# Gated mixing, window and causal attention, ternary feed-forward, routed experts

A Trainium2 kernel in raw Bass, and a series of changes to it. Each change is traced through the code, then its result is given.

For each of four batches, a `Fori` loop on every engine runs a gated token mix, a window attention layer, a feed-forward layer with weights rounded to three levels, and a causal attention layer; later blocks route rows to eight experts and combine them. In attention the tensor engine writes query, key and value products into PSUM banks, the scalar engine evacuates projections and applies `Exp`, and the vector engine forms remainders, adds value biases and reduces score maxima. Queries and keys are split into three bf16 parts by the scalar, Pool and vector engines, and the sync engine's DMAs stack these parts into `qs` and `ks`. The negated maxima join the contraction as three extra rows of `qs` against rows of 1.0 in `ks`, and a column of 1.0 in `vaug` yields the row sums. Counting semaphores such as `qk_mm`, `p1_done`, `v_done` and `max_done` order all engines.

## The inputs

The reference program's inputs, by name, type and shape:

~~~text
x: float32 [4, 512, 256, 4]
L0_tok_W0: float32 [512, 256]
L0_tok_W1: float32 [512, 256]
L0_tok_Wo: float32 [256, 512]
L0_attn_Wq: float32 [256, 256]
L0_attn_bq: float32 [256]
L0_attn_Wk: float32 [256, 256]
L0_attn_bk: float32 [256]
L0_attn_Wv: float32 [256, 256]
L0_attn_bv: float32 [256]
L0_attn_Wo: float32 [256, 256]
L0_attn_bo: float32 [256]
L0_ffn_w_gate: float32 [1024, 256]
L0_ffn_w_up: float32 [1024, 256]
L0_ffn_w_down: float32 [256, 1024]
L1_attn_Wq: float32 [256, 256]
L1_attn_bq: float32 [256]
L1_attn_Wk: float32 [256, 256]
L1_attn_bk: float32 [256]
L1_attn_Wv: float32 [256, 256]
L1_attn_bv: float32 [256]
L1_attn_Wo: float32 [256, 256]
L1_attn_bo: float32 [256]
L1_ffn_wg: float32 [256, 8]
L1_ffn_fc1_w: float32 [8, 1024, 256]
L1_ffn_fc1_b: float32 [8, 1024]
L1_ffn_fc2_w: float32 [8, 1024, 256]
L1_ffn_fc2_b: float32 [8, 256]
L1_ffn_ln_gamma: float32 [256]
L1_ffn_ln_beta: float32 [256]
~~~

## The kernel

This version passes the check below. Parts that the changes do not touch are left out, as marked.

~~~python
from contextlib import ExitStack
import concourse.bass as bass
import numpy as np
from concourse import mybir
F32 = mybir.dt.float32
BF16 = mybir.dt.bfloat16
U32 = mybir.dt.uint32
ALU = mybir.AluOpType
ACT = mybir.ActivationFunctionType
AX = mybir.AxisListType
P = 128
B, S, D = 4, 512, 256
N = B * S
KD = D // P
NT = S // P
NTT = N // P
DE = 512
ME = DE // P
H, DH = 16, 16
SLOT = 32
HG = P // SLOT
NG = H // HG
HB = P // DH
NB = H // HB
Q_PARTS = (0, 0, 1, 0, 2, 1)
K_PARTS = (0, 1, 0, 2, 0, 1)
KS = len(Q_PARTS) * DH
KM = KS + 3
HALF_WINDOW = 64
I0 = 1024
MI = I0 // P
E, HE = 8, 1024
MH = HE // P
CAP = 2 * int(1.25 * ((N + E - 1) // E))
CT = CAP // P
ROWS = E * CAP
HC = CAP // 2
EPS_LN = 1e-5
EPS_Q = 1e-5
EPS_GATE = 1.1920929e-07
MAGIC = 1.5 * 2.0 ** 23
MASKED = -1.0e30
C_ID, C_TRI, C_ONE, C_REV, C_IDX, C_END = 0, 128, 256, 384, 512, 640
M_CAUSAL, M_WINDOW, M_END = 0, S, S + 2 * P
WINDOW, CAUSAL = 0, 1
LAG, TURN = 5, 2
def q_range(kind, kt):
    if kind == CAUSAL:
        return kt * P, S
    return max(0, kt * P - HALF_WINDOW), min(S, (kt + 1) * P + HALF_WINDOW)
def k_range(kind, t):
    if kind == CAUSAL:
        return 0, (t + 1) * P
    return max(0, t * P - HALF_WINDOW), min(S, (t + 1) * P + HALF_WINDOW)
def build(nc, xT, w01, wtok, wattn, wo, battn, brow, wq0, wdn, wgate, consts, masks, w1, w2, b1, b2, lnrow, out):
    disp = nc.dram_tensor("dispatched_rows", (ROWS, D), F32, kind="Internal").ap()
    ydram = nc.dram_tensor("expert_rows", (ROWS + P, D), F32, kind="Internal").ap()
    ctx = ExitStack()
    with ctx:
        def sb(name, shape, dt=F32):
            return ctx.enter_context(nc.sbuf_tensor(name, shape, dt))
        def sem(name):
            return ctx.enter_context(nc.semaphore(name))
# ... lines 64 to 80 left out
        res = sb("res", [P, NT, D])
        hT = sb("hT", [P, KD, S])
        att = sb("att", [P, NT, D])
        attT = sb("attT", [P, KD, S])
        lnx = att
        stat = sb("stat", [P, 4, 6])
        mv = sb("mv", [P, NTT, 2])
        rstd = sb("rstd", [P, NTT, 2])
        small = sb("small", [P, 32])
        wsc = sb("wsc", [P, 16])
        neg_half = sb("neg_half", [P, 4])
        ident = cst[:, C_ID:C_ID + P]
        ones = cst[:, C_ONE:C_ONE + P]
        ps = ctx.enter_context(nc.psum_tensor("ps", [P, 8, 512], F32))
        def bank(i):
            return ps[:, i, :]
        for_x, for_tok, for_attn, for_cst = (sem(n) for n in ("for_x", "for_tok", "for_attn", "for_cst"))
        for_ffn = [sem(f"for_ffn_{n}") for n in ("gate", "up", "down")]
        keys_read = sem("keys_read")
        prep = sem("prep")
        prep_act = sem("prep_act")
        prep_pe = sem("prep_pe")
        prep_pool = sem("prep_pool")
        zeroed = sem("zeroed")
        routed = sem("routed")
        route_pe = sem("route_pe")
        route_act = sem("route_act")
        dve_route = sem("dve_route")
        scattered = sem("scattered")
        gathered = sem("gathered")
        pos_first = sem("pos_first")
        stored = sem("stored")
# ... lines 113 to 120 left out
        for l in range(2):
            for n in ("qk_mm", "ev_done", "p1_done", "rest_done", "p2_done", "part_done", "stack_in0", "stack_in1",
                      "nmax_in0", "nmax_in1", "nparts_done", "nrow_done", "v_mm", "v_done", "s_mm", "max_done", "nm_mm",
                      "st_mm", "exp_done", "sel_done", "pv_mm", "ot_done", "ob_mm", "o_done", "oT_mm", "oT_done",
                      "pr_mm", "res_done"):
# ... lines 126 to 141 left out
        def turn_ends(eng, gate, turn, counter, clear=None):
            if clear is not None:
                eng.wait_ge(counter, 4)
                eng.sem_clear(clear)
                eng.sem_inc(gate, 1)
            else:
                eng.sem_inc(counter, 1)
                eng.wait_ge(gate, turn + 1)
        with ExitStack() as c2:
            def sb2(name, shape, dt=F32):
                return c2.enter_context(nc.sbuf_tensor(name, shape, dt))
            relu_g = att[:, :, :].rearrange("p (a t) d -> p a (t d)", a=2)
            hid = sb2("hid", [P, ME, S])
            qs = sb2("qs", [P, H, S], BF16)
            ks = sb2("ks", [P, H, S], BF16)
            proj = sb2("proj", [P, 2, S])
            parts = sb2("parts", [P, 2 * NB, 3, S], BF16)
            vaug = sb2("vaug", [P, NT, H * SLOT])
            nmax = sb2("nmax", [P, 2, HG, NT])
            nrest = sb2("nrest", [P, HG, NT])
            nparts = sb2("nparts", [P, 2, NT, 3 * HG], BF16)
            nrows = sb2("nrows", [3 * HG, 2, S], BF16)
            junk = sb2("junk", [P, 2, S], BF16)
            probs = sb2("probs", [P, 3, HG, S])
            oT = sb2("oT", [P, NG, S])
            rsum = sb2("rsum", [P, NT, H])
            fq = sb2("fq", [P, D])
            fqb = sb2("fqb", [P, 2, D], BF16)
            fqT = sb2("fqT", [P, 2, KD, P], BF16)
            fr = hid[:, 0:2, :].rearrange("p a n -> p (a n)")
            fsq = hid[:, 2:4, :].rearrange("p a n -> p (a n)")
            fh = sb2("fh", [P, I0])
            fq2 = sb2("fq2", [P, I0], BF16)
            fq2T = sb2("fq2T", [P, MI, P], BF16)
            zero_rows = h3[:, NTT - 2:NTT, :]
            wgu_f = [v[:, :, :].rearrange("p g s -> p (g s)").bitcast(F32)[:, 0:KD * I0] for v in (qs, ks)]
            wdn_f = oT[:, :, :].rearrange("p g s -> p (g s)")
            with nc.Block() as block:
                @block.sync
                def _(sp):
                    for n in range(2):
                        sp.dma_start(wgu_f[n], wq0[n]).then_inc(for_ffn[n], 16)
                    sp.dma_start(wdn_f, wdn).then_inc(for_ffn[2], 16)
                    for k in range(KD):
                        sp.dma_start(tokw[:, k, :], w01[:, k, :]).then_inc(for_tok, 16)
# ... lines 187 to 194 left out
                    def stack(l):
                        for blk in range(NB):
                            for part, ready in enumerate(("p1_done", "p2_done", "part_done")):
                                for is_k in range(2):
                                    i = 2 * blk + is_k
                                    sp.wait_ge(bs[f"{ready}{l}"], i + 1)
                                    dst, order = (ks, K_PARTS) if is_k else (qs, Q_PARTS)
                                    for r in range(len(order)):
                                        if order[r] == part:
                                            sp.dma_start(dst[r * DH:(r + 1) * DH, blk * HB:(blk + 1) * HB, :],
                                                         parts[:, i, part, :]).then_inc(bs[f"stack_in{blk}{l}"], 16)
                        for g in range(NG):
                            sp.wait_ge(bs[f"nrow_done{l}"], g + 1)
                            sp.dma_start(qs[KS:KM, g * HG:(g + 1) * HG, :], nrows[:, g % 2, :]
                                         ).then_inc(bs[f"nmax_in{g % 2}{l}"], 16)
                    with sp.Fori(0, B) as b:
# ... lines 211 to 218 left out
                def _(pool):
# ... lines 220 to 222 left out
                    pool.wait_ge(prep_pool, 2)
                    pool.memset(vaug[:, :, :].rearrange("p t (h s) -> p (t h) s", s=SLOT)[:, :, DH:DH + 1],
                                1.0).then_inc(prep_pool, 1)
                    pool.wait_ge(prep_pool, 3)
                    pool.wait_ge(keys_read, 1)
                    pool.memset(ks[KS:KM, :, :], 1.0).then_inc(prep_pool, 1)
                    def second_parts(l):
                        for i in range(2 * NB):
                            pool.wait_ge(bs[f"rest_done{l}"], i + 1)
                            pool.tensor_copy(parts[:, i, 1, :], proj[:, i % 2, :]).then_inc(bs[f"p2_done{l}"], 1)
                    def residual(l, ready, count):
                        for t in range(NT):
                            if ready is not None:
                                pool.wait_ge(bs[ready], count + t)
                            pool.tensor_tensor(res[:, t, :], h[:, t, :], ar[l][:, D:2 * D],
                                               ALU.add).then_inc(bs[f"res_done{l}"], 1)
                    def select(kind, l):
                        for u in range(NG * NT):
                            kt = u % NT
                            lo, hi = q_range(kind, kt)
                            pool.wait_ge(bs[f"exp_done{l}"], 2 * u + 2)
                            cuts = []
                            if kind == CAUSAL:
                                cuts.append((0, P, 0, 1, -1))
                            else:
                                cut = kt * P + HALF_WINDOW - lo
                                cuts.append((0, cut, lo - kt * P + HALF_WINDOW, 1, -1))
                                cuts.append((cut, hi - lo, 0, -1, 1))
                            for i, (a, z, base, step, mult) in enumerate(cuts):
                                part = probs[:, u % 3, :, a:z]
# ... lines 253 to 256 left out
                    def rstds(n, rows):
                        for t in range(rows):
                            pool.wait_ge(bs[f"var_done{n}"], t + 1)
                            pool.tensor_tensor(rstd[:, t, 0:1], mv[:, t, 1:2], neg_half[:, 0:1],
                                               ALU.pow).then_inc(bs[f"rstd_done{n}"], 1)
                    with pool.Fori(0, B) as b:
# ... lines 263 to 269 left out
                        residual(1, "ln_done1", 1)
                        select(CAUSAL, 1)
                        rstds(2, NT)
                        pool.wait_ge(zeroed, 16 * (ROWS // (2 * P) + 1))
# ... lines 274 to 280 left out
                def _(act):
# ... lines 282 to 291 left out
                    def turned(n, l):
                        for t in range(NT):
                            act.wait_ge(bs[f"hT_mm{n}"], t + 1)
                            act.activation(hT[:, :, t * P:(t + 1) * P],
                                           bank(6 + t % 2)[:, 0:KD * P].rearrange("p (k n) -> p k n", k=KD),
                                           ACT.Copy).then_inc(bs[f"hT_done{n}"], 1)
                    def attention(kind, l):
                        for i in range(2 * NB):
                            act.wait_ge(bs[f"qk_mm{l}"], i + 1)
                            if i >= 2:
                                act.wait_ge(bs[f"part_done{l}"], i - 1)
                            kw = dict(bias=ab[l][:, i:i + 1], scale=1.0 if i % 2 else DH ** -0.5)
                            act.activation(proj[:, i % 2, :], bank(i % 4), ACT.Identity,
                                           **kw).then_inc(bs[f"ev_done{l}"], 1)
                            act.activation(parts[:, i, 0, :], bank(i % 4), ACT.Identity,
                                           **kw).then_inc(bs[f"p1_done{l}"], 1)
                        def maxima_rows(g):
                            act.wait_ge(bs[f"nm_mm{l}"], g + 1)
                            if g >= 2:
                                act.wait_ge(bs[f"nmax_in{g % 2}{l}"], 16 * (g // 2))
                            act.activation(nrows[:, g % 2, :], bank(7).bitcast(BF16)[0:3 * HG, 0:S],
                                           ACT.Copy).then_inc(bs[f"nrow_done{l}"], 1)
                        for u in range(NG * NT):
                            g, kt = divmod(u, NT)
                            lo, hi = q_range(kind, kt)
                            if u == 0:
                                maxima_rows(0)
                            if u >= 3:
                                act.wait_ge(bs[f"pv_mm{l}"], u - 2)
                            for half in range(2):
                                v = 2 * u + half
                                pair = 2 * (1 - half)
                                if (v + LAG - TURN) % (2 * NT) == 0 and v < 2 * NT * (NG - 1):
                                    maxima_rows((v + LAG - TURN) // (2 * NT))
                                act.wait_ge(bs[f"st_mm{l}"], v + 1)
                                act.activation(probs[:, u % 3, pair:pair + 2, 0:hi - lo],
                                               ps[:, 2 * (v % 2):2 * (v % 2) + 2, 0:hi - lo],
                                               ACT.Exp).then_inc(bs[f"exp_done{l}"], 1)
                            if kt == 1 and g:
                                act.wait_ge(bs[f"pv_mm{l}"], NT * g)
                                act.activation(oT[:, g - 1, :], bank(6), ACT.Copy).then_inc(bs[f"ot_done{l}"], 1)
                        act.wait_ge(bs[f"pv_mm{l}"], NT * NG)
                        act.activation(oT[:, NG - 1, :], bank(6), ACT.Copy).then_inc(bs[f"ot_done{l}"], 1)
                        for t in range(NT):
                            act.wait_ge(bs[f"oT_mm{l}"], t + 1)
                            act.activation(attT[:, :, t * P:(t + 1) * P],
                                           bank(6 + t % 2)[:, 0:KD * P].rearrange("p (k n) -> p k n", k=KD),
                                           ACT.Copy).then_inc(bs[f"oT_done{l}"], 1)
                    with act.Fori(0, B) as b:
                        for m in range(ME):
                            act.wait_ge(bs["gu_mm"], m + 1)
                            if m >= 2:
# ... lines 344 to 349 left out
                        def gate_squares(t):
# ... lines 351 to 356 left out
                            act.wait_ge(bs["fgu_mm"], t + 1)
                            act.activation(hid[:, 0:2, :], ps[:, 0:2, :],
                                           ACT.Relu).then_inc(bs["act_chain"], 1)
                            act.wait_ge(bs["act_chain"], t + 1)
# ... lines 361 to 373 left out
                        turned(1, 0)
                        attention(CAUSAL, 1)
                        turned(2, 0)
                        act.wait_ge(bs["hT_done2"], NT)
                        turn_ends(act, go[0], b, arrived)
                @block.tensor
                def _(pe):
                    mm = pe.matmul
                    def turn(n, ready):
                        def one(t):
                            pe.wait_ge(bs[ready], t + 1)
                            if t >= 2:
                                pe.wait_ge(bs[f"hT_done{n}"], t - 1)
                            for k in range(KD):
                                ins = pe.transpose(bank(6 + t % 2)[:, k * P:(k + 1) * P],
                                                   h[:, t, k * P:(k + 1) * P], ident)
                            ins.then_inc(bs[f"hT_mm{n}"], 1)
                        return one
                    def attention(kind, l, hT_ready):
                        w = aw[l]
                        pe.wait_ge(bs[hT_ready], NT)
                        def queries_keys(blk):
                            for is_k in range(2):
                                i = 2 * blk + is_k
                                c = (is_k * NB + blk) * P
                                for k in range(KD):
                                    ins = mm(bank(i % 4), w[:, k, c:c + P], hT[:, k, :], start=(k == 0),
                                             stop=(k == KD - 1))
                                ins.then_inc(bs[f"qk_mm{l}"], 1)
                        queries_keys(0)
                        for t in range(NT):
                            if t >= 2:
                                pe.wait_ge(bs[f"v_done{l}"], t - 1)
                            for k in range(KD):
                                ins = mm(bank(4 + t % 2)[:, 0:D], hT[:, k, t * P:(t + 1) * P],
                                         w[:, k, 2 * D:], start=(k == 0), stop=(k == KD - 1))
                            ins.then_inc(bs[f"v_mm{l}"], 1)
                        queries_keys(1)
                        pe.wait_ge(bs[f"v_done{l}"], NT)
                        def scores(g, t, pair):
                            if t == 0 and pair == 0:
                                blk = g * HG // HB
                                pe.wait_ge(bs[f"stack_in{blk}{l}"], 16 * 2 * len(Q_PARTS))
                            lo, hi = k_range(kind, t)
                            for j in (pair, pair + 1):
                                i = g * NT * HG + t * HG + j
                                if i >= 2:
                                    pe.wait_ge(bs[f"max_done{l}"], i - 1)
                                hd = g * HG + j
                                mm(bank(4 + j % 2)[:, 0:hi - lo], qs[0:KS, hd, t * P:(t + 1) * P],
                                   ks[0:KS, hd, lo:hi], start=True, stop=True).then_inc(bs[f"s_mm{l}"], 1)
                        def maxima(g):
                            pe.wait_ge(bs[f"nparts_done{l}"], g + 1)
                            if g:
                                pe.wait_ge(bs[f"nrow_done{l}"], g)
                            for t in range(NT):
                                ins = pe.transpose(bank(7).bitcast(BF16)[0:3 * HG, t * P:(t + 1) * P],
                                                   nparts[:, g % 2, t, :], identb[:, :])
                            ins.then_inc(bs[f"nm_mm{l}"], 1)
                        def scores_T(g, kt, half):
                            u = g * NT + kt
                            v = 2 * u + half
                            pair = 2 * (1 - half)
                            lo, hi = q_range(kind, kt)
                            if kt == 0 and half == 0:
                                pe.wait_ge(bs[f"nmax_in{g % 2}{l}"], 16 * (g // 2 + 1))
                            if v >= 2:
                                pe.wait_ge(bs[f"exp_done{l}"], v - 1)
                            for i in range(2):
                                j = pair + i
                                hd = g * HG + j
                                ins = mm(bank(2 * (v % 2) + i)[:, 0:hi - lo], ks[0:KM, hd, kt * P:(kt + 1) * P],
                                         qs[0:KM, hd, lo:hi], start=True, stop=True)
                            ins.then_inc(bs[f"st_mm{l}"], 1)
                        def values(g, kt):
                            u = g * NT + kt
                            lo, hi = q_range(kind, kt)
                            pe.wait_ge(bs[f"sel_done{l}"], u + 1)
                            if kt == 0 and g:
                                pe.wait_ge(bs[f"ot_done{l}"], g)
                            for j in range(HG):
                                hd = g * HG + j
                                ins = mm(bank(6)[SLOT * j:SLOT * j + SLOT, lo:hi],
                                         vaug[:, kt, hd * SLOT:(hd + 1) * SLOT], probs[:, u % 3, j, 0:hi - lo],
                                         start=(kt == 0), stop=(kt == NT - 1), skip_group_check=True,
                                         tile_position=(0, SLOT * j))
                            ins.then_inc(bs[f"pv_mm{l}"], 1)
# ... lines 461 to 477 left out
                        def heads_back(t):
                            if t == 0:
                                pe.wait_ge(bs[f"ot_done{l}"], NG)
                            if t >= 2:
                                pe.wait_ge(bs[f"o_done{l}"], t - 1)
                            for g in range(NG):
                                ins = pe.transpose(bank(4 + t % 2)[:, g * P:(g + 1) * P],
                                                   oT[:, g, t * P:(t + 1) * P], ident)
                            ins.then_inc(bs[f"ob_mm{l}"], 1)
                        def heads_turn(t):
                            pe.wait_ge(bs[f"o_done{l}"], t + 1)
                            if t >= 2:
                                pe.wait_ge(bs[f"oT_done{l}"], t - 1)
                            for k in range(KD):
                                ins = pe.transpose(bank(6 + t % 2)[:, k * P:(k + 1) * P],
                                                   att[:, t, k * P:(k + 1) * P], ident)
                            ins.then_inc(bs[f"oT_mm{l}"], 1)
                        def project(t):
                            pe.wait_ge(bs[f"oT_done{l}"], t + 1)
                            if t >= 2:
                                pe.wait_ge(bs[f"lns_done{2 * l}"], t - 1)
                            for k in range(KD):
                                ins = mm(bank(t % 2)[:, 0:D], attT[:, k, t * P:(t + 1) * P], awo[l][:, k, :],
                                         start=(k == 0), stop=(k == KD - 1))
                            ins.then_inc(bs[f"pr_mm{l}"], 1)
# ... lines 503 to 510 left out
                    pe.wait_ge(prep, 1)
                    mm(bank(7)[:, 0:4], ones, wsc[:, 0:4], start=True, stop=True).then_inc(prep_pe, 1)
                    pe.wait_ge(for_x, 16 * 2)
                    pe.wait_ge(for_tok, 16 * 3)
                    pe.wait_ge(prep_pool, 4)
                    pe.wait_ge(prep, 2)
                    with pe.Fori(0, B) as b:
                        for m in range(ME):
                            if m >= 2:
                                pe.wait_ge(bs["hid_done"], m - 1)
                            for n in range(2):
                                c = n * DE + m * P
                                for k in range(KD):
                                    ins = mm(bank(2 * (m % 2) + n), tokw[:, k, c:c + P], x_sb[:, k, :],
                                             start=(k == 0), stop=(k == KD - 1))
                            ins.then_inc(bs["gu_mm"], 1)
                        turn0 = turn(0, "h0_done")
                        pe.wait_ge(bs["hid_done"], ME)
                        for t in range(NT + 1):
                            if t < NT:
                                if t >= 2:
                                    pe.wait_ge(bs["h0_done"], t - 1)
                                for m in range(ME):
                                    ins = mm(bank(4 + t % 2)[:, 0:D], hid[:, m, t * P:(t + 1) * P], tokwo[:, m, :],
                                             start=(m == 0), stop=(m == ME - 1))
                                ins.then_inc(bs["h0_mm"], 1)
# ... lines 537 to 540 left out
                        def f_turn(t):
                            pe.wait_ge(bs["fq_done"], t + 1)
                            if t >= 2:
                                pe.wait_ge(bs["fqT_done"], t - 1)
                            for k in range(KD):
                                ins = pe.transpose(bank(6 + t % 2).bitcast(BF16)[:, k * P:(k + 1) * P],
                                                   fqb[:, t % 2, k * P:(k + 1) * P], identb[:, :])
                            ins.then_inc(bs["fq_mm"], 1)
                        def f_up(t):
                            pe.wait_ge(bs["fqT_done"], t + 1)
                            if t:
                                pe.wait_ge(bs["fh_done"], t)
                            else:
                                pe.wait_ge(bs["lns_done0"], NT)
                            for n in range(4):
                                for k in range(KD):
                                    ins = mm(bank(n), fqT[:, t % 2, k, :], qgu[:, k, n * 512:(n + 1) * 512],
                                             start=(k == 0), stop=(k == KD - 1))
                            ins.then_inc(bs["fgu_mm"], 1)
                        def f_turn2(t):
                            pe.wait_ge(bs["fq2_done"], t + 1)
                            if t:
                                pe.wait_ge(bs["fq2T_done"], t)
                            for k in range(MI):
                                ins = pe.transpose(bank(4).bitcast(BF16)[:, k * P:(k + 1) * P],
                                                   fq2[:, k * P:(k + 1) * P], identb[:, :])
                            ins.then_inc(bs["fq2_mm"], 1)
                        def f_down(t):
                            pe.wait_ge(bs["fq2T_done"], t + 1)
                            if t:
                                pe.wait_ge(bs["lns_done1"], t)
                            for k in range(MI):
                                ins = mm(bank(5)[:, 0:D], fq2T[:, k, :], qdn[:, k, :], start=(k == 0),
                                         stop=(k == MI - 1))
                            ins.then_inc(bs["fdn_mm"], 1)
# ... lines 576 to 584 left out
                        for t in range(NT):
                            turn1(t)
                        attention(CAUSAL, 1, "hT_done1")
                        turn2 = turn(2, "ln_done2")
                        for t in range(NT):
                            turn2(t)
                        pe.wait_ge(bs["hT_done2"], NT)
                        for t in range(NT):
                            for k in range(KD):
                                ins = mm(bank(4)[:, t * E:(t + 1) * E], hT[:, k, t * P:(t + 1) * P], gatew[:, k, :],
                                         start=(k == 0), stop=(k == KD - 1))
                        ins.then_inc(bs["lg_mm"], 1)
# ... lines 597 to 599 left out
                def _(dve):
                    done = [0]
                    def link(ins):
                        done[0] += 1
                        ins.then_inc(bs["dve_chain"], 1)
                        dve.wait_ge(bs["dve_chain"], done[0])
# ... lines 606 to 618 left out
                    for n in (1, 0, 2):
                        w = ws[n]
                        q = qgu[:, :, n * I0:(n + 1) * I0] if n < 2 else qdn[:, :, :]
                        link(dve.tensor_scalar(w, w, wsc[:, 8 + n:9 + n], MAGIC, ALU.mult, ALU.add))
                        link(dve.tensor_scalar(w, w, MAGIC + 1.0, MAGIC - 1.0, ALU.min, ALU.max))
# ... lines 624 to 631 left out
                    for l in range(2):
                        ab_q = ab[l][:, :].rearrange("p (b c) -> p b c", c=2)[:, :, 0:1]
                        link(dve.tensor_scalar(ab_q, ab_q, DH ** -0.5, None, ALU.mult))
                    dve.nop().then_inc(prep, 1)
                    dve.sem_clear(bs["dve_chain"])
                    done[0] = 0
                    def ln_sum(n, t, psum, res_in, scale=None):
                        o = lnx[:, t, :]
                        if scale is None:
                            ins = dve.tensor_tensor(o, psum, res_in, ALU.add)
                        else:
                            ins = dve.scalar_tensor_tensor(o, psum, scale, res_in, ALU.mult, ALU.add)
                        ins.then_inc(bs[f"lns_done{n}"], 1)
# ... lines 645 to 649 left out
                    def ln_out(n, t):
                        dve.wait_ge(bs[f"rstd_done{n}"], t + 1)
                        dve.tensor_scalar(h[:, t, :], lnx[:, t, :], mv[:, t, 0:1], rstd[:, t, 0:1], ALU.subtract,
                                          ALU.mult).then_inc(bs[f"ln_done{n}"], 1)
                    def attention(kind, l):
                        def remainders(blk):
                            for i in range(2 * blk, 2 * blk + 2):
                                dve.wait_ge(bs[f"p1_done{l}"], i + 1)
                                dve.tensor_tensor(proj[:, i % 2, :], proj[:, i % 2, :], parts[:, i, 0, :],
                                                  ALU.subtract).then_inc(bs[f"rest_done{l}"], 1)
                            for i in range(2 * blk, 2 * blk + 2):
                                dve.wait_ge(bs[f"p2_done{l}"], i + 1)
                                dve.tensor_tensor(parts[:, i, 2, :], proj[:, i % 2, :], parts[:, i, 1, :],
                                                  ALU.subtract).then_inc(bs[f"part_done{l}"], 1)
                        remainders(0)
                        for t in range(NT):
                            dve.wait_ge(bs[f"v_mm{l}"], t + 1)
                            dve.tensor_tensor(vaug[:, t, :].rearrange("p (h s) -> p h s", s=SLOT)[:, :, 0:DH],
                                              bank(4 + t % 2)[:, 0:D].rearrange("p (h s) -> p h s", s=DH),
                                              ar[l][:, 0:D].rearrange("p (h s) -> p h s", s=DH),
                                              ALU.add).then_inc(bs[f"v_done{l}"], 1)
                        remainders(1)
                        for g in range(NG):
                            for t in range(NT):
                                lo, hi = k_range(kind, t)
                                if kind == CAUSAL:
                                    mask = maskb[:, M_CAUSAL + S - (hi - lo):M_CAUSAL + S]
                                else:
                                    c = M_WINDOW + lo - (t * P - HALF_WINDOW)
                                    mask = maskb[:, c:c + hi - lo]
                                for j in range(HG):
                                    i = g * NT * HG + t * HG + j
                                    dve.wait_ge(bs[f"s_mm{l}"], i + 1)
                                    dve.tensor_tensor_reduce(
                                        out=junk[:, j % 2, 0:hi - lo], in0=bank(4 + j % 2)[:, 0:hi - lo], in1=mask,
                                        scale=-1.0, scalar=3.0e38, op0=ALU.add, op1=ALU.min,
                                        accum_out=nmax[:, g % 2, j, t:t + 1]
                                    ).then_inc(bs[f"max_done{l}"], 1)
                            split_maxima(l, g)
                        for t in range(NT):
                            heads = bank(4 + t % 2).rearrange("p (h s) -> p h s", s=SLOT)
                            dve.wait_ge(bs[f"ob_mm{l}"], t + 1)
                            link(dve.reciprocal(rsum[:, t, :].rearrange("p (h o) -> p h o", o=1),
                                                heads[:, :, DH:DH + 1]))
                            dve.tensor_tensor(att[:, t, :].rearrange("p (h s) -> p h s", s=DH), heads[:, :, 0:DH],
                                              rsum[:, t, :].rearrange("p (h o) -> p h o", o=1).to_broadcast(
                                                  [P, H, DH]), ALU.mult).then_inc(bs[f"o_done{l}"], 1)
                        dve.wait_ge(bs[f"res_done{l}"], NT)
                        for t in range(NT + 1):
                            if t < NT:
# ... lines 700 to 703 left out
                    def split_maxima(l, g):
                        dve.wait_ge(bs[f"max_done{l}"], NT * HG * (g + 1))
                        full = nmax[:, g % 2, :, :]
                        dst = nparts[:, g % 2, :, :].rearrange("p t (c j) -> p j t c", c=3)
# ... lines 708 to 728 left out
                    def hidden(t):
                        c = small[:, 8 * (t % 4):8 * (t % 4) + 8]
                        dve.wait_ge(bs["fsq_done"], t + 1)
                        dve.tensor_tensor(fh[:, :].rearrange("p (a n) -> p a n", a=2),
                                          hid[:, 2:4, :], ps[:, 2:4, :],
                                          ALU.mult).then_inc(bs["fh_done"], 1)
                        dve.wait_ge(bs["fh_done"], t + 1)
# ... lines 736 to 747 left out
                    with dve.Fori(0, B) as b:
# ... lines 749 to 760 left out
                        for t in range(NT):
# ... lines 762 to 767 left out
                            ln_out(1, t)
                        attention(CAUSAL, 1)
                        dve.wait_ge(bs["lg_mm"], 1)
                        dve.tensor_copy(logits[:, bass.ds(b * NT, NT), :],
# ... lines 772 to 776 left out
        with ExitStack() as c3:
            def sb3(name, shape, dt=F32):
                return c3.enter_context(nc.sbuf_tensor(name, shape, dt))
            R = {n: sb3(f"r_{n}", [P, NTT, E]) for n in ("e", "p", "q", "m0", "m1", "t0")}
# ... lines 781 to 802 left out
            with nc.Block() as block:
                def load_weights(eng, e, s, sem_):
                    eng.dma_start(w1s[:, s, :, :], w1[bass.ds(e, 1), :, :, :].rearrange("o p k n -> p (o k) n")
                                  ).then_inc(sem_, 16)
                    eng.dma_start(w2s[:, s, :, :], w2[bass.ds(e, 1), :, :, :].rearrange("o p k n -> p (o k) n")
                                  ).then_inc(sem_, 16)
                    eng.dma_start(b2s[:, s, :], b2[bass.ds(e, 1), :, :].rearrange("o p n -> p (o n)")
                                  ).then_inc(sem_, 16)
                def load_rows(eng, e, s, sem_):
                    eng.dma_start(dx[:, s, :, :], dx_v[bass.ds(e, 1), :, :, :].rearrange("o p t d -> p (o t) d")
                                  ).then_inc(sem_, 16)
# ... lines 814 to 847 left out
                def _(pe):
                    mm = pe.matmul
                    pe.wait_ge(route_pe, 1)
                    mf = mk[:, :, :, :].rearrange("p a b c -> p (a b c)")
                    mm(bank(0)[:, 0:2 * E * NTT], trib[:, 0:P], mf, start=True, stop=True)
                    mm(bank(1)[:, 0:2 * E * NTT], trib[:, P:2 * P], mf, start=True, stop=True).then_inc(route_pe, 1)
                    pe.wait_ge(wa_in, 16 * 6)
                    def turn_rows(s):
                        for t in range(CT):
                            n = s * CT + t
                            if n >= 2:
                                pe.wait_ge(es["xT_done"], n - 1)
                            for k in range(KD):
                                ins = pe.transpose(bank(6 + n % 2)[:, k * P:(k + 1) * P],
                                                   dx[:, s, t, k * P:(k + 1) * P], ident)
                            ins.then_inc(es["xT_mm"], 1)
                    def fc1(s):
                        pe.wait_ge(es["xT_done"], CT * (s + 1))
                        for m in range(MH):
# ... lines 867 to 869 left out
                            for c in range(2):
                                for k in range(KD):
                                    ins = mm(bank(2 * (n % 2) + c)[:, 0:HC], w1s[:, s, k, m * P:(m + 1) * P],
                                             dxT[:, s, k, c * HC:(c + 1) * HC], start=(k == 0), stop=(k == KD - 1))
                            ins.then_inc(es["f1_mm"], 1)
                    def fc2(s):
                        pe.wait_ge(es["silu_done"], MH * (s + 1))
                        for t in range(CT):
                            n = s * CT + t
                            if n >= 2:
                                pe.wait_ge(es["y_done"], n - 1)
                            for m in range(MH):
                                ins = mm(bank(4 + n % 2)[:, 0:D], hTe[:, m, t * P:(t + 1) * P], w2s[:, s, m, :],
                                         start=(m == 0), stop=(m == MH - 1))
                            ins.then_inc(es["f2_mm"], 1)
# ... lines 885 to 915 left out
                    def link(ins):
                        done[0] += 1
                        ins.then_inc(dve_route, 1)
                        dve.wait_ge(dve_route, done[0])
                    def bc(v):
                        return v.rearrange("p (t o) -> p t o", o=1).to_broadcast([P, NTT, E])
# ... lines 922 to 983 left out
                        def evac_rows(s):
                            for t in range(CT):
                                n = s * CT + t
                                dve.wait_ge(es["xT_mm"], n + 1)
                                dve.tensor_copy(dxT[:, s, :, t * P:(t + 1) * P],
                                                bank(6 + n % 2)[:, 0:KD * P].rearrange("p (k n) -> p k n", k=KD)
                                                ).then_inc(es["xT_done"], 1)
                        def evac_out(s):
                            for t in range(CT):
                                n = s * CT + t
                                dve.wait_ge(es["f2_mm"], n + 1)
                                if t == 0 and s:
                                    dve.wait_ge(es["y_out"], 16)
                                dve.tensor_tensor(ysb[:, t, :], bank(4 + n % 2)[:, 0:D], b2s[:, s, :],
                                                  ALU.add).then_inc(es["y_done"], 1)
# ... lines 999 to 1015 left out
                def _(sp):
                    with sp.Fori(0, B) as b:
                        sp.wait_ge(cs["fin_done"], NT)
                        sp.dma_start(outv[bass.ds(b, 1), :, :, :].rearrange("o p t d -> p (o t) d"),
                                     n2).then_inc(cs["out_done"], 16)
                        sp.wait_ge(cs["out_done"], 16)
                        turn_ends(sp, go[2], b, c_arrived, clear=combine_range)
                @block.gpsimd
                def _(pool):
                    def gather(t):
                        for k in range(2):
                            pool.indirect_dma_start(
                                out=y_at[k][:, t, :], out_offset=None, in_=ydram,
                                in_offset=bass.IndirectOffsetOnAxis(ap=pos_turn[:, k, t:t + 1], axis=0)
                            ).then_inc(gathered, 16)
# ... lines 1031 to 1055 left out
                def _(act):
                    with act.Fori(0, B) as b:
                        turn_ends(act, go[2], b, c_arrived)
                @block.tensor
                def _(pe):
                    with pe.Fori(0, B) as b:
                        turn_ends(pe, go[2], b, c_arrived)
# ... lines 1063 to 1065 left out
                    def link(ins):
                        done[0] += 1
                        ins.then_inc(cs["c_chain"], 1)
                        dve.wait_ge(cs["c_chain"], done[0])
                    def moments(n, x):
                        link(dve.bn_stats(stat[:, n % 2, :], x))
                        link(dve.bn_aggr(mv[:, n, :], stat[:, n % 2, :]))
                        dve.tensor_scalar(mv[:, n, 1:2], mv[:, n, 1:2], EPS_LN, None,
                                          ALU.add).then_inc(cs["cvar_done"], 1)
                    with dve.Fori(0, B) as b:
                        def tile(v, t):
                            return v[:, bass.ds(b * NT + t, 1), :].rearrange("p o d -> p (o d)")
# ... lines 1078 to 1106 left out
def kernel(**inputs):
# ... lines 1108 to 1110 left out
    def rows(w):
        return w.reshape(-1, P, w.shape[1]).transpose(1, 0, 2)
    def wide(*vs):
        return np.broadcast_to(np.concatenate(vs)[None], (P, sum(v.size for v in vs)))
    def by_dim(w):
        return w.reshape(-1, NB, HB, DH).swapaxes(2, 3).reshape(w.shape)
# ... lines 1117 to 1153 left out
    aps = [nc.dram_tensor(n, v.shape, mybir.dt.from_np(v.dtype), kind="ExternalInput").ap() for n, v in ins.items()]
    out = nc.dram_tensor("out", (B, S, D), F32, kind="ExternalOutput").ap()
# ... lines 1156 to 1158 left out
~~~

## The check

Each version is built for the chip and then run in the instruction-level simulator with its race detector on. The run must end, and the outputs must be finite and agree with the reference within bounds. A version can fail by a data race (a PSUM bank conflict among them), a semaphore race, a deadlock, NaN or inf, wrong values, a read of memory that it has not written, or a refusal by the build. The simulator fills memory that was never written with NaN and refuses most reads of bytes that still belong to an earlier tile.

## Change 1, to the kernel above

~~~diff
--- before.py
+++ after.py
@@ -94,6 +94,14 @@
         ps = ctx.enter_context(nc.psum_tensor("ps", [P, 8, 512], F32))
         def bank(i):
             return ps[:, i, :]
+        def score_slots(kind):
+            return 2 if kind == CAUSAL else 4
+        def score_slot(kind, j):
+            return bank(4 + j % 2 if kind == CAUSAL else 2 + j % 4)
+        def pair_slot(kind, v, width):
+            if kind == CAUSAL:
+                return ps[:, 2 * (v % 2):2 * (v % 2) + 2, 0:width]
+            return bank(v % 2).rearrange("p (a n) -> p a n", a=2)[:, :, 0:width]
         for_x, for_tok, for_attn, for_cst = (sem(n) for n in ("for_x", "for_tok", "for_attn", "for_cst"))
         for_ffn = [sem(f"for_ffn_{n}") for n in ("gate", "up", "down")]
         keys_read = sem("keys_read")
@@ -168,6 +176,9 @@
             fq = sb2("fq", [P, D])
             fqb = sb2("fqb", [P, 2, D], BF16)
             fqT = sb2("fqT", [P, 2, KD, P], BF16)
+            def junk_slot(kind, j, width):
+                c = 0 if kind == CAUSAL else j // 2 * 2 * P
+                return junk[:, j % 2, c:c + width]
             fr = hid[:, 0:2, :].rearrange("p a n -> p (a n)")
             fsq = hid[:, 2:4, :].rearrange("p a n -> p (a n)")
             fh = sb2("fh", [P, I0])
@@ -325,7 +336,7 @@
                                     maxima_rows((v + LAG - TURN) // (2 * NT))
                                 act.wait_ge(bs[f"st_mm{l}"], v + 1)
                                 act.activation(probs[:, u % 3, pair:pair + 2, 0:hi - lo],
-                                               ps[:, 2 * (v % 2):2 * (v % 2) + 2, 0:hi - lo],
+                                               pair_slot(kind, v, hi - lo),
                                                ACT.Exp).then_inc(bs[f"exp_done{l}"], 1)
                             if kt == 1 and g:
                                 act.wait_ge(bs[f"pv_mm{l}"], NT * g)
@@ -401,14 +412,12 @@
                                              stop=(k == KD - 1))
                                 ins.then_inc(bs[f"qk_mm{l}"], 1)
                         queries_keys(0)
-                        for t in range(NT):
-                            if t >= 2:
-                                pe.wait_ge(bs[f"v_done{l}"], t - 1)
+                        queries_keys(1)
+                        for t in range(NT):
                             for k in range(KD):
-                                ins = mm(bank(4 + t % 2)[:, 0:D], hT[:, k, t * P:(t + 1) * P],
+                                ins = mm(bank(4 + t)[:, 0:D], hT[:, k, t * P:(t + 1) * P],
                                          w[:, k, 2 * D:], start=(k == 0), stop=(k == KD - 1))
                             ins.then_inc(bs[f"v_mm{l}"], 1)
-                        queries_keys(1)
                         pe.wait_ge(bs[f"v_done{l}"], NT)
                         def scores(g, t, pair):
                             if t == 0 and pair == 0:
@@ -417,10 +426,11 @@
                             lo, hi = k_range(kind, t)
                             for j in (pair, pair + 1):
                                 i = g * NT * HG + t * HG + j
-                                if i >= 2:
-                                    pe.wait_ge(bs[f"max_done{l}"], i - 1)
+                                slots = score_slots(kind)
+                                if i >= slots:
+                                    pe.wait_ge(bs[f"max_done{l}"], i - slots + 1)
                                 hd = g * HG + j
-                                mm(bank(4 + j % 2)[:, 0:hi - lo], qs[0:KS, hd, t * P:(t + 1) * P],
+                                mm(score_slot(kind, j)[:, 0:hi - lo], qs[0:KS, hd, t * P:(t + 1) * P],
                                    ks[0:KS, hd, lo:hi], start=True, stop=True).then_inc(bs[f"s_mm{l}"], 1)
                         def maxima(g):
                             pe.wait_ge(bs[f"nparts_done{l}"], g + 1)
@@ -442,7 +452,7 @@
                             for i in range(2):
                                 j = pair + i
                                 hd = g * HG + j
-                                ins = mm(bank(2 * (v % 2) + i)[:, 0:hi - lo], ks[0:KM, hd, kt * P:(kt + 1) * P],
+                                ins = mm(pair_slot(kind, v, hi - lo)[:, i, :], ks[0:KM, hd, kt * P:(kt + 1) * P],
                                          qs[0:KM, hd, lo:hi], start=True, stop=True)
                             ins.then_inc(bs[f"st_mm{l}"], 1)
                         def values(g, kt):
@@ -662,13 +672,13 @@
                                 dve.tensor_tensor(parts[:, i, 2, :], proj[:, i % 2, :], parts[:, i, 1, :],
                                                   ALU.subtract).then_inc(bs[f"part_done{l}"], 1)
                         remainders(0)
+                        remainders(1)
                         for t in range(NT):
                             dve.wait_ge(bs[f"v_mm{l}"], t + 1)
                             dve.tensor_tensor(vaug[:, t, :].rearrange("p (h s) -> p h s", s=SLOT)[:, :, 0:DH],
-                                              bank(4 + t % 2)[:, 0:D].rearrange("p (h s) -> p h s", s=DH),
+                                              bank(4 + t)[:, 0:D].rearrange("p (h s) -> p h s", s=DH),
                                               ar[l][:, 0:D].rearrange("p (h s) -> p h s", s=DH),
                                               ALU.add).then_inc(bs[f"v_done{l}"], 1)
-                        remainders(1)
                         for g in range(NG):
                             for t in range(NT):
                                 lo, hi = k_range(kind, t)
@@ -681,7 +691,7 @@
                                     i = g * NT * HG + t * HG + j
                                     dve.wait_ge(bs[f"s_mm{l}"], i + 1)
                                     dve.tensor_tensor_reduce(
-                                        out=junk[:, j % 2, 0:hi - lo], in0=bank(4 + j % 2)[:, 0:hi - lo], in1=mask,
+                                        out=junk_slot(kind, j, hi - lo), in0=score_slot(kind, j)[:, 0:hi - lo], in1=mask,
                                         scale=-1.0, scalar=3.0e38, op0=ALU.add, op1=ALU.min,
                                         accum_out=nmax[:, g % 2, j, t:t + 1]
                                     ).then_inc(bs[f"max_done{l}"], 1)
~~~

The window layer's scores move to four slots in banks 2 to 5 and its score pairs to halves of banks 0 and 1, and both layers' value products take banks 4 to 7 after both query and key blocks. Two things are to be checked: whether `v_done` frees banks 2 and 3 for `scores`, and whether `pair_slot` halves hold both heads intact until `exp_done`.

In the window layer `scores` writes banks 2 to 5. `queries_keys(1)` filled banks 2 and 3, and the scalar engine, a strict FIFO, reads them before posting `p1_done` 3 and 4. The vector engine's `remainders(1)` awaits `p1_done` 4 ahead of every addition, and the tensor engine awaits `v_done` at `NT`, 4. Those reads, and the additions' reads of banks 4 to 7, therefore precede the first score. Score `i` then awaits `max_done` at `i - 3`, which counts score `i - 4`, the last user of its bank. `remainders(1)` needs no value product, because `queries_keys(1)` now precedes the value loop.

Window widths are 192, 256, 256 and 192, and each `pair_slot` half has 256 fp32 columns. Both heads are single matmuls with `start=True`; the Trainium skill's PSUM page says that this clears flag bits over the bank, not data, so the first half survives. Matmuls complete in order, so `st_mm` covers both. Pair `v` awaits `exp_done` at `v - 1`, which counts `Exp` number `v - 2`, the last reader of `bank(v % 2)`. Scores stay off banks 0 and 1.

Verdict: it passes the check.

Result: the version passed the check.

## Change 2, to the kernel above

~~~diff
--- before.py
+++ after.py
@@ -662,6 +662,7 @@
                                 dve.tensor_tensor(parts[:, i, 2, :], proj[:, i % 2, :], parts[:, i, 1, :],
                                                   ALU.subtract).then_inc(bs[f"part_done{l}"], 1)
                         remainders(0)
+                        remainders(1)
                         for t in range(NT):
                             dve.wait_ge(bs[f"v_mm{l}"], t + 1)
                             dve.tensor_tensor(vaug[:, t, :].rearrange("p (h s) -> p h s", s=SLOT)[:, :, 0:DH],
~~~

The vector engine's `attention` gains a call of `remainders(1)` before the value additions, and the later call stays. Two things are to be checked: whether `p1_done` can reach the counts that the added call awaits before any `v_done` is posted, and whether running `remainders(1)` twice leaves `parts`, `rest_done` and `part_done` as their readers expect.

The scalar engine posts `p1_done` once per `i`, after awaiting `qk_mm` at `i + 1`. `queries_keys(0)` posts `qk_mm` 1 and 2, and `queries_keys(1)` posts 3 and 4. The tensor engine reaches `queries_keys(1)` only after the value loop, which at `t` = 2 awaits `v_done` 1. The additions that post `v_done` now stand behind a `remainders(1)` that starts by awaiting `p1_done` 3.

The circle closes with `v_done` at 0. The tensor engine issues the value products for `t` = 0 and 1 and stops for `v_done` 1. `qk_mm` stays at 2, so the scalar engine stops for 3 and `p1_done` stays at 2. The vector engine stops for `p1_done` 3 and never posts `v_done` 1.

Running `remainders(1)` twice is a second fault. It would subtract `parts[:, i, 0, :]` from `proj` again and rewrite `parts[:, i, 2, :]`, taking `rest_done` and `part_done` to 6 where readers await at most 4. The first call never returns, so this is not reached.

Verdict: it deadlocks.

Result: the version deadlocked.

~~~text
DeadlockException: Deadlock detected!
simulate(): machine quiescent with 61 timeline(s) still parked — deadlock:
  core 0 I-117: parked on SemWait { wait: SyncWait { sync_type: semaphore, id: 156, ant_name: Some("p1_done0"), wait_mode: sem_ge_imm, wait_value: Some(3), wait_reg: None }, receive_overhead_ns: 0 }
  core 0 I-1855: parked on SemWait { wait: SyncWait { sync_type: semaphore, id: 156, ant_name: Some("p1_done0"), wait_mode: sem_ge_imm, wait_value: Some(3), wait_reg: None }, receive_overhead_ns: 7 }
  core 0 I-1857: parked on DeviceAcquire { device: Engine { engine: DVE, component: WAIT_STAGE }, role: OTHER, parts: DeviceParts { mask: 65535, mode: 0 } }
  core 0 I-1859: parked on DeviceAcquire { device: Engine { engine: DVE, component: WAIT_STAGE }, role: OTHER, parts: DeviceParts { mask: 65535, mode: 0 } }
[cut]
~~~

## Change 3, to the kernel above

~~~diff
--- before.py
+++ after.py
@@ -94,6 +94,12 @@
         ps = ctx.enter_context(nc.psum_tensor("ps", [P, 8, 512], F32))
         def bank(i):
             return ps[:, i, :]
+        def score_slots(kind):
+            return 2 if kind == CAUSAL else 4
+        def score_slot(kind, j):
+            if kind == CAUSAL:
+                return bank(4 + j % 2)
+            return bank(4 + j % 2)[:, j // 2 * 2 * P:(j // 2 + 1) * 2 * P]
         for_x, for_tok, for_attn, for_cst = (sem(n) for n in ("for_x", "for_tok", "for_attn", "for_cst"))
         for_ffn = [sem(f"for_ffn_{n}") for n in ("gate", "up", "down")]
         keys_read = sem("keys_read")
@@ -417,10 +423,11 @@
                             lo, hi = k_range(kind, t)
                             for j in (pair, pair + 1):
                                 i = g * NT * HG + t * HG + j
-                                if i >= 2:
-                                    pe.wait_ge(bs[f"max_done{l}"], i - 1)
+                                slots = score_slots(kind)
+                                if i >= slots:
+                                    pe.wait_ge(bs[f"max_done{l}"], i - slots + 1)
                                 hd = g * HG + j
-                                mm(bank(4 + j % 2)[:, 0:hi - lo], qs[0:KS, hd, t * P:(t + 1) * P],
+                                mm(score_slot(kind, j)[:, 0:hi - lo], qs[0:KS, hd, t * P:(t + 1) * P],
                                    ks[0:KS, hd, lo:hi], start=True, stop=True).then_inc(bs[f"s_mm{l}"], 1)
                         def maxima(g):
                             pe.wait_ge(bs[f"nparts_done{l}"], g + 1)
@@ -662,13 +669,13 @@
                                 dve.tensor_tensor(parts[:, i, 2, :], proj[:, i % 2, :], parts[:, i, 1, :],
                                                   ALU.subtract).then_inc(bs[f"part_done{l}"], 1)
                         remainders(0)
+                        remainders(1)
                         for t in range(NT):
                             dve.wait_ge(bs[f"v_mm{l}"], t + 1)
                             dve.tensor_tensor(vaug[:, t, :].rearrange("p (h s) -> p h s", s=SLOT)[:, :, 0:DH],
-                                              bank(4 + t % 2)[:, 0:D].rearrange("p (h s) -> p h s", s=DH),
+                                              bank(4 + t)[:, 0:D].rearrange("p (h s) -> p h s", s=DH),
                                               ar[l][:, 0:D].rearrange("p (h s) -> p h s", s=DH),
                                               ALU.add).then_inc(bs[f"v_done{l}"], 1)
-                        remainders(1)
                         for g in range(NG):
                             for t in range(NT):
                                 lo, hi = k_range(kind, t)
@@ -681,7 +688,7 @@
                                     i = g * NT * HG + t * HG + j
                                     dve.wait_ge(bs[f"s_mm{l}"], i + 1)
                                     dve.tensor_tensor_reduce(
-                                        out=junk[:, j % 2, 0:hi - lo], in0=bank(4 + j % 2)[:, 0:hi - lo], in1=mask,
+                                        out=junk[:, j % 2, 0:hi - lo], in0=score_slot(kind, j)[:, 0:hi - lo], in1=mask,
                                         scale=-1.0, scalar=3.0e38, op0=ALU.add, op1=ALU.min,
                                         accum_out=nmax[:, g % 2, j, t:t + 1]
                                     ).then_inc(bs[f"max_done{l}"], 1)
~~~

Window scores take four half-bank slots in banks 4 and 5, the vector engine calls `remainders(1)` before the value additions, and those additions read `bank(4 + t)`. Two things are to be checked: whether the tensor engine can issue `queries_keys(1)` while `remainders(1)` precedes every `v_done`, and whether each `v_mm` product lies in the bank that its addition reads.

The tensor engine's order is unchanged: `queries_keys(0)`, the value loop, then `queries_keys(1)`. The loop awaits `v_done` 1 at `t` = 2. On the vector engine `remainders(1)` now precedes the additions, and it awaits `p1_done` 3. The scalar engine posts that count only after `qk_mm` 3, which comes from `queries_keys(1)`.

So with `v_done` at 0 the tensor engine stops before the third value product, `qk_mm` stays at 2, the scalar engine stops for `qk_mm` 3, `p1_done` stays at 2, and the vector engine stops for `p1_done` 3 ahead of the addition that would post `v_done` 1. Each waits for the next, and none can move.

The value matmul writes `bank(4 + t % 2)` and the addition reads `bank(4 + t)`, so `t` = 2 and 3 would take banks 6 and 7, which hold no value product. The half-bank slots would also let score 2 be written to bank 4 while the vector engine reads score 0 there. Both faults lie behind the stopped waits, so the deadlock is met first.

Verdict: it deadlocks.

Result: the version deadlocked.

~~~text
DeadlockException: Deadlock detected!
simulate(): machine quiescent with 61 timeline(s) still parked — deadlock:
  core 0 I-117: parked on SemWait { wait: SyncWait { sync_type: semaphore, id: 156, ant_name: Some("p1_done0"), wait_mode: sem_ge_imm, wait_value: Some(3), wait_reg: None }, receive_overhead_ns: 0 }
  core 0 I-1853: parked on SemWait { wait: SyncWait { sync_type: semaphore, id: 156, ant_name: Some("p1_done0"), wait_mode: sem_ge_imm, wait_value: Some(3), wait_reg: None }, receive_overhead_ns: 7 }
  core 0 I-1855: parked on DeviceAcquire { device: Engine { engine: DVE, component: WAIT_STAGE }, role: OTHER, parts: DeviceParts { mask: 65535, mode: 0 } }
  core 0 I-1857: parked on DeviceAcquire { device: Engine { engine: DVE, component: WAIT_STAGE }, role: OTHER, parts: DeviceParts { mask: 65535, mode: 0 } }
[cut]
~~~
